# A change to a kernel

A Trainium2 kernel in raw Bass. Each change is traced through the code before it is run; then its result is given, and at the end why.

## The inputs

From the reference program:

~~~python
kernel_name = 'mk_flamingo_gated_d2_seqx_r4_f0cb65'
~~~

The reference program's inputs, by name, type and shape:

~~~text
x: float32 [16, 100, 256]
ctx_1024: float32 [16, 361, 256]
mask_Bx1xSxS2_bk1: bool [16, 1, 100, 361]
g_xattn: float32 [2]
g_ffn: float32 [2]
L0_xattn_Wq: float32 [256, 256]
L0_xattn_bq: float32 [256]
L0_xattn_Wk: float32 [256, 256]
L0_xattn_bk: float32 [256]
L0_xattn_Wv: float32 [256, 256]
L0_xattn_bv: float32 [256]
L0_xattn_Wo: float32 [256, 256]
L0_xattn_bo: float32 [256]
L0_ffn_W_gate_router: float32 [256, 8]
L0_ffn_expert_bias: float32 [8]
L0_ffn_Wg: float32 [8, 256, 192]
L0_ffn_Wu: float32 [8, 256, 192]
L0_ffn_Wd: float32 [8, 192, 256]
L0_ffn_Wg_s: float32 [256, 192]
L0_ffn_Wu_s: float32 [256, 192]
L0_ffn_Wd_s: float32 [192, 256]
L1_xattn_W_q: float32 [256, 256]
L1_xattn_W_k: float32 [256, 256]
L1_xattn_W_v: float32 [256, 256]
L1_xattn_W_o: float32 [256, 256]
L1_xattn_b_o: float32 [256]
L1_ffn_gate_W: float32 [8, 256]
L1_ffn_gate_b: float32 [8]
L1_ffn_wi_W: float32 [1024, 256]
L1_ffn_wi_b: float32 [1024]
L1_ffn_wo_W: float32 [256, 1024]
L1_ffn_wo_b: float32 [256]
L1_ffn_lora_A: float32 [8, 4, 256]
L1_ffn_lora_B: float32 [8, 1024, 4]
~~~

## The kernel

This version passes the check below. Parts that the changes do not touch are left out, as marked.

~~~python
import concourse.bass as bass
from concourse import mybir
from contextlib import ExitStack
F32 = mybir.dt.float32
F32R = mybir.dt.float32r
BF16 = mybir.dt.bfloat16
U8 = mybir.dt.uint8
U32 = mybir.dt.uint32
ALU = mybir.AluOpType
ACT = mybir.ActivationFunctionType
AX = mybir.AxisListType
B, S, S2, D, H = 16, 100, 361, 256, 16
HD = D // H
P = 128
KT = D // P
# ... lines 16 to 18 left out
GT = GB * S
NKT = -(-S2 // P)
KROWS = [min(P, S2 - t * P) for t in range(NKT)]
HQ = 4
NHG = H // HQ
SBANKS = (2, 3)
SBANKS0 = (2, 3, 0, 1)
Q3_AT = (7, 10)
QBANK = (0, 2, 6, 6)
E, F = 8, 192
FTOT = F + E * F
NFT0 = -(-F // P) + E * F // P
# ... lines 31 to 43 left out
def build(nc, io, out):
    ctx = ExitStack()
    with ctx:
        def sb(name, shape, dt=F32):
            return ctx.enter_context(nc.sbuf_tensor(name, shape, dt))
        def sem(name):
            return ctx.enter_context(nc.semaphore(name))
        def dram(name, shape, dt):
            return nc.dram_tensor(name, shape, dt, kind="Internal").ap()
        ps = ctx.enter_context(nc.psum_tensor("ps", [P, 8, 512], F32))
# ... lines 54 to 60 stand in the diff
        bo_b = [sb(f"bo_b{l}", [S, D]) for l in range(2)]
        gates = sb("gates", [P, 4])
        stat = sb("stat", [S, B, 6])
        mean_var = sb("mean_var", [S, B, 2])
        var_eps = sb("var_eps", [S, B])
        rstd = sb("rstd", [S, B])
        neg_half = sb("neg_half", [S, B])
        xn = sb("xn", [S, GB, D])
        xT = sb("xT", [P, KT, B * S])
# ... lines 70 to 74 left out
        s_started = sem("counts_started")
        s_ident = sem("ident_loaded")
        s_bias = sem("key_query_bias_loaded")
        s_const = sem("const_loaded")
        s_x = [sem(f"x_or_router_weights_loaded{g}") for g in range(NG)]
        s_wbc = s_x
        s_wa = [{n: sem(f"attn{l}_w{n}") for n in "kqvo"} for l in range(2)]
        s_wq = [sem(f"wq_scaled{l}") for l in range(2)]
        s_wf = [sem(f"ffn_weights{l}") for l in range(2)]
        s_setup = sem("setup_vec")
        s_gates = sem("gates_ready")
        s_wg = sem("router_and_gate_weights_loaded")
# ... lines 87 to 92 left out
        sn = {n: sem(f"norm_{n}") for n in ("stat", "mv", "veps", "rstd", "xn", "xnT", "xT")}
        sq = [{n: sem(f"q_{n}{u}") for n in ("ready", "q1", "rest1", "q2", "q3", "stored")} for u in range(2)]
        JQ = NG // 2
        AN = ("k_ready", "k1", "k_rest1", "k2", "k3", "v_ready", "v_copied", "bias", "biasT", "s_ready", "max",
              "mhi", "msplit", "mT", "mp", "sT", "exp", "pv", "o_copied", "oT", "rec", "on", "onv", "onT", "onT_copied", "wo",
              "addb", "x")
        sa = [{n: sem(f"a{l}_{n}") for n in AN if l == 0 or n not in ("bias", "biasT", "onv")} for l in range(2)]
# ... lines 100 to 105 stand in the diff
                                          "whi", "wlo", "xh", "xl", "hi", "lo")}
        s1 = {n: sem(f"f1_{n}") for n in ("lgT", "lg_copied", "lg", "rt", "rT", "rT_copied", "h_ready", "h", "y",
                                          "y_copied", "yT", "x", "whi", "wlo", "xh", "xl", "hi", "lo", "rTl")}
        s_ones = sem("ones_kept")
        s_rows = sem("stack_rows_restored")
        s_vones = sem("value_ones_restored")
        s_out = sem("out_stored")
        GA = E1 * R1 + E1
        T = {}
        def overlay(place, *groups):
            base, end = nc.sbuf_base, nc.sbuf_base
            for group in groups:
                with ExitStack() as scope:
                    for name, shape, dt in group:
                        T[name] = scope.enter_context(nc.sbuf_tensor(name, shape, dt))
                    end = max(end, nc.sbuf_base)
            ctx.enter_context(nc.sbuf_tensor(place, [P, (end - base) // 4], F32))
        def asb(name, shape, dt=F32):
            return ctx.enter_context(nc.sbuf_tensor(name, shape, dt))
# ... lines 125 to 139 left out
        overlay("stack_place",
# ... lines 141 to 149 left out
                + [("wih", [P, KT, F1], F32R), ("BTh", [E1 * R1, F1], F32R), ("woh", [P, NFT1, D], F32R),
                   ("rTh", [E1 * R1, B * S], F32R), ("rTl", [E1 * R1, B * S], F32R)])
        kp, kr, lgT, yT, prob, wbc, xh, xl = (T[n] for n in ("kp", "kr", "lgT", "yT", "prob", "wbc", "xh", "xl"))
        qr, qp, gu, hh, hlo, hhi, KS, QS, masku, maskTu, biasq, biasT = (
            [T[f"{n}{p}"] for p in range(2)]
            for n in ("qr", "qp", "gu", "hh", "hlo", "hhi", "KS", "QS", "masku", "maskTu", "biasq", "biasT"))
        V1 = [T[f"V1_{p}"] for p in range(2)]
        wT, wrT = T["wrT"][0:E, :], T["wrT"]
        Wg, Wu, Wd, Wgh, Wuh, Wdh, Wgl, Wul, Wdl = (T[f"W{n}{part}"] for part in ("", "h", "l") for n in "gud")
# ... lines 159 to 165 stand in the diff
        mp = asb("mp", [MROWS * H, S], BF16)
        ident_bf = asb("ident_bf", [P, P], BF16)
        rec = asb("rec", [S, H])
        Wr = asb("Wr", [P, KT, E])
        ebias = asb("ebias", [S, E])
        sc = asb("sc", [S, B, E])
        bsc = asb("bsc", [S, B, E])
        mx8 = asb("mx8", [S, B, 8])
        ix8 = asb("ix8", [S, B, 8], U32)
# ... lines 175 to 190 left out
        def keys(n):
            return KROWS[n]
        def tile_rows0(i):
            return F - P if i == 1 else P
        def scaled(i):
            return sum(1 + (t * P // F != (t * P + P - 1) // F) for t in range(i - 1))
# ... lines 197 to 206 stand in the diff
            def ctx_load(l, n, p, fresh):
                a, d = sa[l], sd
# ... lines 209 to 215 stand in the diff
                    sp.sem_inc(s_held, 1)
                sp.dma_start(masku[p][:, :], io["mask"][n]).then_inc(s_mask[p], 16)
                sp.dma_start(maskTu[p][:, :, :], io["maskT"][n]).then_inc(s_mask[p], 16)
            def k_store(l, n, p, idx):
                a, d = sa[l], sd
                if idx > 0 if isinstance(idx, int) else True:
                    for half in range(2):
                        sp.wait_ge(d["kload"][half][p], 32 * idx)
# ... lines 224 to 233 left out
            def k_load(l, n, p, idx, half, fresh):
                a, d = sa[l], sd
                if half == 0:
                    sp.wait_ge(d["kst"][p], 16 * len(KRUNS) * (idx + 1))
                    sp.sem_inc(s_held, 1)
                if not fresh:
                    sp.wait_ge(a["sT"], START + NKT * NHG * (n - 2) + NKT * NHG // 2 * (half + 1))
# ... lines 241 to 264 left out
            def small_vectors():
                sp.dma_start(bv_b[:, :], io["L0_xattn_bv"].partition_broadcast(S)).then_inc(s_const, 16)
                sp.dma_start(bo_b[0][:, :], io["L0_xattn_bo"].partition_broadcast(S)).then_inc(s_const, 16)
                sp.dma_start(bo_b[1][:, :], io["L1_xattn_b_o"].partition_broadcast(S)).then_inc(s_const, 16)
                sp.dma_start(gates[:, 0:2], io["g_xattn"].partition_broadcast(P)).then_inc(s_const, 16)
                sp.dma_start(gates[:, 2:4], io["g_ffn"].partition_broadcast(P)).then_inc(s_const, 16)
                sp.dma_start(iota8[:, :], io["iota8"].partition_broadcast(S)).then_inc(s_const, 16)
                sp.dma_start(ebias[:, :], io["L0_ffn_expert_bias"].partition_broadcast(S)).then_inc(s_const, 16)
                sp.dma_start(gb_b[:, :], io["L1_ffn_gate_b"].partition_broadcast(S)).then_inc(s_const, 16)
                sp.dma_start(wob[:, :], io["L1_ffn_wo_b"]).then_inc(s_const, 16)
            def ffn0_weights(j):
                if j == 0:
                    sp.dma_start(Wr[:, :, :], io["L0_ffn_W_gate_router"].rearrange("(k p) e -> p k e", p=P)).then_inc(s_wg, 16)
                w, sh, ro = ((Wg, "L0_ffn_Wg_s", "L0_ffn_Wg"), (Wu, "L0_ffn_Wu_s", "L0_ffn_Wu"))[j]
                loaded = (s_wg, s_wf[0])[j]
                sp.dma_start(w[:, :, 0:F], io[sh].rearrange("(k p) f -> p k f", p=P)).then_inc(loaded, 16)
                for k in range(KT):
                    sp.dma_start(w[:, k, F:FTOT].rearrange("p (e f) -> p e f", e=E),
                                 io[ro][:, k * P:(k + 1) * P].rearrange("e p f -> p e f")).then_inc(loaded, 16)
            def later_weights():
                ffn0_weights(1)
                sp.dma_start(Wd[:, 0, :], io["L0_ffn_Wd_s"][0:P]).then_inc(s_wf[0], 16)
                sp.dma_start(Wd[0:F - P, 1, :], io["L0_ffn_Wd_s"][P:F]).then_inc(s_wf[0], 16)
                sp.dma_start(Wd[:, 2:, :], io["L0_ffn_Wd"].rearrange("e f d -> (e f) d").rearrange("(t p) d -> p t d", p=P)).then_inc(s_wf[0], 16)
                for n in "kqvo":
                    sp.dma_start(w_attn[1][n][:, :, :], io[f"L1_xattn_W_{n}"].rearrange("(k p) n -> p k n", p=P)).then_inc(s_wa[1][n], 16)
                sp.dma_start(WgA[:, :, 0:E1 * R1], io["loraAT"].rearrange("(k p) n -> p k n", p=P)).then_inc(s_wf[1], 16)
                sp.dma_start(WgA[:, :, E1 * R1:GA], io["gateT"].rearrange("(k p) n -> p k n", p=P)).then_inc(s_wf[1], 16)
                sp.dma_start(wib[:, :], io["L1_ffn_wi_b"]).then_inc(s_wf[1], 16)
# ... lines 294 to 305 stand in the diff
                if l == 1:
                    sp.wait_ge(sa[0]["x"], START + B)
                ctx_load(l, 0, 0, True)
                if l == 0:
                    x_load()
                ctx_load(l, 1, 1, True)
                if l == 0:
# ... lines 313 to 316 left out
                    sp.wait_ge(s_setup, NSETUP)
                    sp.dma_start(KS[0][SROWS:KSROWS, :], KS[1][SROWS:KSROWS, :]).then_inc(s_rows, 16)
                    sp.dma_start(KS[0][0:SROWS, H * S2:], KS[1][0:SROWS, H * S2:]).then_inc(s_rows, 16)
                    sp.dma_start(scr_ones, KS[1][SROWS:KSROWS, :]).then_inc(s_ones, 16)
                    sp.dma_start(scr_pad, KS[1][0:SROWS, H * S2:]).then_inc(s_ones, 16)
                if l == 1:
                    sp.wait_ge(s0["y"], START + NFT0 * NG)
                    sp.wait_ge(s_ones, 32)
                    for p in range(2):
                        sp.dma_start(KS[p][SROWS:KSROWS, :], scr_ones).then_inc(s_rows, 16)
                        sp.dma_start(KS[p][0:SROWS, H * S2:], scr_pad).then_inc(s_rows, 16)
# ... lines 328 to 332 left out
                sp.wait_ge(sq[0]["stored"], START + 16 * NST * (l * JQ + 1))
# ... lines 334 to 380 left out
        def _(pool):
# ... lines 382 to 454 left out
            def scale_hidden(g):
                for i in range(2, NFT0):
# ... lines 457 to 465 left out
                    else:
                        half = F * (e + 1) - (i - 2) * P
# ... lines 468 to 482 left out
        def _(act):
# ... lines 484 to 487 left out
            act.dma_start(ident[:, :], io["ident"]).then_inc(s_ident, 16)
            act.dma_start(w0[1][:, :, :], io["L0_xattn_Wq"].rearrange("(k p) n -> p k n", p=P)).then_inc(s_wa[0]["q"], 16)
            act.dma_start(w0[2][:, :, :], io["L0_xattn_Wv"].rearrange("(k p) n -> p k n", p=P)).then_inc(s_wa[0]["v"], 16)
            act.dma_start(w0[3][:, :, :], io["L0_xattn_Wo"].rearrange("(k p) n -> p k n", p=P)).then_inc(s_wa[0]["o"], 16)
            act.wait_ge(s_started, 3)
            act.wait_ge(s_bias, 32)
            nc.scalar.activation(bq4[0][:, :], bq4[0][:, :], ACT.Copy, scale=SCALE).then_inc(s_wq[0], 1)
            def norm(p, g):
                act.wait_ge(sn["xnT"], START + GB + B * p + GB * (g + 1))
                bank = NBANKS[p][g]
                nc.scalar.activation(xT[:, :, g * GT:(g + 1) * GT], ps[:, bank:bank + KT, 0:GT], ACT.Copy).then_inc(sn["xT"], 1)
            def scale_q(l):
                act.wait_ge(s_wa[l]["q"], 16)
                nc.scalar.activation(w_attn[l]["q"][:, :, :], w_attn[l]["q"][:, :, :], ACT.Copy, scale=SCALE).then_inc(s_wq[l], 1)
# ... lines 502 to 509 left out
            def q_second(l, g):
                u, j = g % 2, g // 2
                q = sq[u]
                act.wait_ge(q["rest1"], START + KT * (l * JQ + j + 1))
                nc.scalar.activation(qp[u][:, 1, :, :], qr[u][:, :, :], ACT.Copy).then_inc(q["q2"], 1)
            def copy_logits(l, g):
# ... lines 516 to 521 stand in the diff
                    act.wait_ge(d["kst"][stored[0]], 16 * len(KRUNS) * stored[1])
                act.wait_ge(a["k_ready"], START + KT * n + m + 1)
                nc.scalar.activation(kp[:, 0, m, :], ps[:, 4 + m, 0:S2], ACT.Identity, bias=bk[l][:, m:m + 1]).then_inc(a["k1"], 1)
            def k_second(l, n):
                a = sa[l]
                act.wait_ge(a["k_rest1"], START + KT * (n + 1))
                nc.scalar.activation(kp[:, 1, :, :], kr[:, :, :], ACT.Copy).then_inc(a["k2"], 1)
            def v_copy(l, n, p, part):
                a = sa[l]
                act.wait_ge(a["v_ready"], START + 2 * n + part + 1)
                if part == 0:
                    nc.scalar.activation(V1[p][:, 0:2, :, 0:HD],
                                         ps[:, 4, :].rearrange("p (t h e) -> p t h e", t=2, h=H), ACT.Copy).then_inc(a["v_copied"], 1)
                else:
                    nc.scalar.activation(V1[p][0:KROWS[2], 2, :, 0:HD],
                                         ps[0:KROWS[2], 5, 0:D].rearrange("p (h e) -> p h e", h=H), ACT.Copy).then_inc(a["v_copied"], 1)
            def copy_o(l, b):
                a = sa[l]
                act.wait_ge(a["pv"], START + NHG * (b + 2))
                nc.scalar.activation(oT_sb[:, :], ps[:, 6, 0:HQ * S], ACT.Copy).then_inc(a["o_copied"], 1)
            def copy_on(l, b):
                a = sa[l]
                act.wait_ge(a["onT"], START + b + 1)
                nc.scalar.activation(onT[:, :, :], ps[:, 7, 0:KT * S], ACT.Copy).then_inc(a["onT_copied"], 1)
            def exps(l, b, hg, tiles):
                a = sa[l]
                if 0 in tiles:
                    act.wait_ge(a["pv"], START + NHG * b + hg + 1)
                for t in tiles:
                    c = hg * NKT + t
                    act.wait_ge(a["sT"], START + NKT * NHG * b + c + 1)
                    nc.scalar.activation(prob[0:KROWS[t], t, hg, :], ps[0:KROWS[t], c % 2, 0:HQ * S],
                                         ACT.Exp).then_inc(a["exp"], 1)
            def max_load(l, n, p, loaded, bank):
                a, d = sa[l], sd
# ... lines 557 to 559 left out
                nc.scalar.activation(mp[:, :], ps[0:MROWS * H, bank, 0:S], ACT.Copy).then_inc(a["mp"], 1)
                act.wait_ge(a["mp"], START + n + 1)
                act.dma_start(QS[p][SROWS:KSROWS, :, :], mp[:, :]).then_inc(d["mload"][p], 16)
# ... lines 563 to 572 stand in the diff
                        v_copy(l, b + 1, 1 - u, part)
                else:
                    high(ffn[l], *EARLY[l][1][:2])
                    norm(2 * l + 1, 0)
                exps(l, b, 2, range(NKT))
                if not has_b:
                    norm(2 * l + 1, 1)
# ... lines 580 to 593 stand in the diff
                    scale_q(l)
                k_second(l, 0)
                if l == 0:
                    norm(Q0, 0)
                    act.wait_ge(s_setup, NSETUP)
# ... lines 599 to 609 left out
                for m in range(KT):
                    k_first(l, 1, m, (0, l * IB + 1))
                k_second(l, 1)
# ... lines 613 to 616 left out
                if l == 0:
                    act.wait_ge(s_ident, 16)
                    nc.scalar.activation(ident_bf[:, :], ident[:, :], ACT.Copy).then_inc(s_gates, 1)
# ... lines 620 to 629 stand in the diff
                step(l, 1, 1, l * IB, True, True, True, True)
                with act.Fori(1, B // 2 - 2) as i:
                    for u in range(2):
                        step(l, 2 * i + u, u, i + l * IB, True, True, True, True)
# ... lines 634 to 652 left out
            def high(s, dst, src):
                nc.scalar.activation(dst, src, ACT.Copy).then_inc(s["whi"], 1)
            def tokens_high(s, g, ups, count):
                act.wait_ge(s[ups], START + count * g)
                nc.scalar.activation(xh[:, :, :], xT[:, :, bass.ds(g * GT, GT)], ACT.Copy).then_inc(s["xh"], 1)
# ... lines 658 to 663 left out
            def copy_router(part):
                g0, g1 = PARTS[part]
                act.wait_ge(s0["wT"], START + part + 1)
                nc.scalar.activation(wT[:, g0 * GT:g1 * GT].rearrange("e (g n) -> e g n", n=GT), ps[0:E, 4 + g0:4 + g1, 0:GT],
                                     ACT.Copy).then_inc(s0["wT_copied"], 1)
# ... lines 669 to 672 left out
            def hidden_high(i, g):
                rows = tile_rows0(i)
                act.wait_ge(s0["y"], START + NFT0 * g + max(i - 1, 0))
                if i < 2:
                    act.wait_ge(s0["gu"], START + NFT0 * g + i + 1)
                else:
                    act.wait_ge(s0["h"], START + scaled(NFT0 - 1) * g + scaled(i))
                nc.scalar.activation(hhi[i % 2][0:rows, :], hh[i % 2][0:rows, :], ACT.Copy).then_inc(s0["hi"], 1)
            def group0(g, first, last):
                for i in range(NFT0):
                    rows = tile_rows0(i)
                    act.wait_ge(s0["g"], START + NFT0 * g + i + 1)
                    act.wait_ge(s0["gu"], START + NFT0 * g + max(i - 1, 0))
                    nc.scalar.activation(sg[i % 2][0:rows, :], ps[0:rows, i % 2, 0:GT], ACT.Silu).then_inc(s0["silu"], 1)
                    if first and i == 1:
# ... lines 688 to 690 left out
                    if first and i == 5:
                        norm(F0, GE)
                    if first and i == 7:
                        copy_logits(0, GE)
                    if first and i == 8:
# ... lines 696 to 701 stand in the diff
                if not last:
                    tokens_high(s0, g + 1, "u", NFT0)
                act.wait_ge(s0["y"], START + NFT0 * (g + 1))
                nc.scalar.activation(yT[:, :, :], ps[:, 4:4 + KT, 0:GT], ACT.Copy).then_inc(s0["y_copied"], 1)
# ... lines 706 to 710 left out
            act.dma_start(wiT[:, :, :], io["wiT"].rearrange("(k p) n -> p k n", p=P)).then_inc(s_wf[1], 16)
            act.dma_start(woT[:, :, :], io["woT"].rearrange("(t p) n -> p t n", p=P)).then_inc(s_wf[1], 16)
            act.dma_start(BT[:, :], io["loraBT"]).then_inc(s_wf[1], 16)
            attn(1)
            high(s1, woh[:, :, :], woT[:, :, :])
            def copy_lora(part):
                g0, g1 = PARTS[part]
                act.wait_ge(s1["rT"], START + part + 1)
                nc.scalar.activation(rTh[:, g0 * GT:g1 * GT].rearrange("e (g n) -> e g n", n=GT), ps[0:E1 * R1, 4 + g0:4 + g1, 0:GT],
                                     ACT.Copy).then_inc(s1["rT_copied"], 1)
            copy_lora(0)
            def group1(g, first, last):
                for i in range(NFT1):
# ... lines 724 to 727 left out
                    nc.scalar.activation(hhi[i % 2][:, :], hh[i % 2][:, :], ACT.Copy).then_inc(s1["hi"], 1)
# ... lines 729 to 743 left out
            group1(NG - 1, False, True)
        @block.vector
        def _(dve):
# ... lines 747 to 752 stand in the diff
                nc.vector.bn_stats(stat[:, b, :], x_sb[:, b, :]).then_inc(sn["stat"], 1)
            def stats_end(p, b0, b1):
                dve.wait_ge(sn["stat"], START + B * p + b1)
                for b in range(b0, b1):
                    nc.vector.bn_aggr(mean_var[:, b, :], stat[:, b, :]).then_inc(sn["mv"], 1)
            def norm(p, g):
                dve.wait_ge(sn["rstd"], START + NG * p + g + 1)
                if p > 0:
                    dve.wait_ge((sa[0], s0, sa[1])[p - 1]["x"], START + GB * (g + 1))
                for t in range(GB):
                    b = g * GB + t
                    dve.wait_ge(sn["xnT"], START + B * p + b + 1)
                    nc.vector.tensor_scalar(xn[:, t, :], x_sb[:, b, :], mean_var[:, b, 0:1], rstd[:, b:b + 1],
                                            ALU.subtract, ALU.mult).then_inc(sn["xn"], 1)
            def q_rest(l, g):
# ... lines 768 to 770 left out
                for m in range(KT):
                    dve.wait_ge(q["q1"], START + KT * (l * JQ + j) + m + 1)
                    nc.vector.scalar_tensor_tensor(qr[u][:, m, :], ps[:, QBANK[g] + m, 0:GT], bq4[l][:, m:m + 1], qp[u][:, 0, m, :],
                                                   ALU.add, ALU.subtract).then_inc(q["rest1"], 1)
# ... lines 775 to 824 left out
            def lora_low(part):
                g0, g1 = PARTS[part]
                t = slice(g0 * GT, g1 * GT)
# ... lines 828 to 833 stand in the diff
                    dve.wait_ge(a["k3"], START + n)
                dve.wait_ge(a["k1"], START + KT * n + m + 1)
                nc.vector.scalar_tensor_tensor(kr[:, m, :], ps[:, 4 + m, 0:S2], bk[l][:, m:m + 1], kp[:, 0, m, :],
                                               ALU.add, ALU.subtract).then_inc(a["k_rest1"], 1)
            def maxima(l, n, p, h0, h1, banks):
                a = sa[l]
                if h0 == 0:
                    if l == 0:
                        dve.wait_ge(a["bias"], START + n + 1)
                        dve.sem_inc(s_held, 1)
                    dve.wait_ge(a["mT"], START + n)
                    dve.sem_inc(s_held, 1)
                for h in range(h0, h1):
                    if l == 0:
                        dve.wait_ge(a["s_ready"], START + H * n + h + 1)
                        dve.sem_inc(s_held, 1)
                        nc.vector.tensor_tensor_reduce(ps[0:S, banks[h % len(banks)], 0:S2], ps[0:S, banks[h % len(banks)], 0:S2], biasq[p][:, :], 1.0,
                                                       -3.0e38, ALU.add, ALU.max, mx[:, h:h + 1]).then_inc(a["max"], 1)
                    else:
                        dve.wait_ge(a["s_ready"], START + H * n + h + 1)
                        nc.vector.reduce_max(mx[:, h:h + 1], ps[0:S, banks[h % len(banks)], 0:S2], axis=AX.X).then_inc(a["max"], 1)
            def split_max(l, n):
                a = sa[l]
                dve.wait_ge(a["max"], START + H * (n + 1))
# ... lines 858 to 860 left out
                nc.vector.tensor_copy(mxs[:, 0:H], mxb[:, :]).then_inc(a["msplit"], 1)
                nc.vector.scalar_tensor_tensor(mxs[:, H:MROWS * H], mx[:, :], -1.0, mxb[:, :],
                                               ALU.mult, ALU.subtract).then_inc(a["msplit"], 1)
            def divide(l, b):
# ... lines 865 to 870 left out
                dst = on if l == 0 else onv
                nc.vector.tensor_tensor(dst[:, :].rearrange("q (h e) -> q h e", h=H), o[:, :, 0:HD],
                                        bc(rec[:, :].unsqueeze(2), [S, H, HD]), ALU.mult).then_inc(a["on"], 1)
# ... lines 874 to 876 left out
            def add_bias(l, b):
                a = sa[l]
                dve.wait_ge(a["wo"], START + b + 1)
                nc.vector.tensor_tensor(xb[:, :], ps[0:S, 7, D:2 * D], bo_b[l][:, :], ALU.add).then_inc(a["addb"], 1)
# ... lines 881 to 884 left out
                                               ALU.mult, ALU.add).then_inc(a["x"], 1)
                stats(2 * l + 1, b, a["x"], b + 1)
            def step(l, b, u, i, has_o, has_k, has_2, has_b):
# ... lines 888 to 898 stand in the diff
                    maxima(l, b + 1, 1 - u, 9, H, SBANKS)
                    split_max(l, b + 1)
# ... lines 901 to 911 stand in the diff
                    norm(Q0, 0)
                    norm(Q0, 1)
# ... lines 914 to 917 left out
                else:
                    for m in range(KT):
                        k_rest(l, 0, m)
                    q_rest(l, 0)
                    norm(Q1, GE)
                for m in range(KT):
                    k_rest(l, 1, m)
# ... lines 925 to 934 stand in the diff
                    dve.wait_ge(s_gates, 2)
                step(l, 0, 0, l * IB, False, True, True, True)
                step(l, 1, 1, l * IB, True, True, True, True)
                with dve.Fori(1, B // 2 - 2) as i:
                    for u in range(2):
                        step(l, 2 * i + u, u, i + l * IB, True, True, True, True)
# ... lines 941 to 994 left out
            def group0(g, first, last):
                for i in range(NFT0):
                    rows = tile_rows0(i)
                    dve.wait_ge(s0["silu"], START + NFT0 * g + i + 1)
                    dve.wait_ge(s0["u"], START + NFT0 * g + i + 1)
                    if i < 2:
                        dve.wait_ge(s0["y"], START + NFT0 * g)
                        dst = hh[i % 2]
                    else:
                        dve.wait_ge(s0["h"], START + scaled(NFT0 - 1) * g + scaled(max(i - 2, 1)))
                        dst = gu[i % 2]
                    nc.vector.tensor_tensor(dst[0:rows, :], ps[0:rows, 2 + i % 2, 0:GT], sg[i % 2][0:rows, :],
                                            ALU.mult).then_inc(s0["gu"], 1)
                    if first and i == 0:
                        for j, (wrows, t) in enumerate(((P, slice(0, 1)), (F - P, slice(1, 2)), (P, slice(2, NFT0)))):
                            low(s0, 2 * KT + j + 1, Wdl[0:wrows, t, :], Wd[0:wrows, t, :], Wdh[0:wrows, t, :])
                    if i > 0:
                        hidden_low(s0, i - 1, NFT0 * g, tile_rows0(i - 1))
                    if first and i == 3:
# ... lines 1014 to 1019 stand in the diff
                if not last:
                    tokens_low(s0, g + 1)
# ... lines 1022 to 1034 left out
            def group1(g, first, last):
# ... lines 1036 to 1041 left out
                if first:
                    lora_low(1)
                if not last:
# ... lines 1045 to 1047 left out
            with dve.Fori(1, NG - 1) as g:
                group1(g, False, False)
            group1(NG - 1, False, True)
# ... lines 1051 to 1056 stand in the diff
                if before:
                    pe.wait_ge(sn["xT"], START + NG * p + before[-1] + 1)
                for t in range(GB):
                    pe.wait_ge(sn["xn"], START + B * p + GB * g + t + 1)
# ... lines 1061 to 1063 left out
                    x.then_inc(sn["xnT"], 1)
            def project_q(l, g, m):
                q = sq[g % 2]
                if m == 0:
                    pe.wait_ge(sn["xT"], START + NG * 2 * l + (g + 1 if g < 1 + l else NG))
                    if g == 3:
                        pe.wait_ge(sq[0]["rest1"], START + KT * JQ * (l + 1))
# ... lines 1071 to 1074 left out
            def logits(l, g):
# ... lines 1076 to 1080 left out
                pe.wait_ge(sn["xT"], START + NG * (2 * l + 1) + g + 1)
# ... lines 1082 to 1085 left out
                for k in range(KT):
                    x = mm(ps[0:n, LBANK[g], 0:GT], w[:, k, :], xT[:, k, g * GT:(g + 1) * GT], start=k == 0, stop=k == KT - 1)
                x.then_inc(s["lgT"], 1)
            def turn_logits(l, part):
                s, n = ((s0, E), (s1, GA))[l]
                g0, g1 = PARTS[part]
                pe.wait_ge(s["lg_copied"], START + g1)
                for b in range(g0 * GB, g1 * GB):
# ... lines 1094 to 1120 stand in the diff
                a = sa[l]
                if not isinstance(n, int) or H * n + h >= len(banks):
                    pe.wait_ge(a["max"], START + H * n + h + 1 - len(banks))
                mm(ps[0:S, banks[h % len(banks)], 0:S2], QS[p][0:SROWS, h, :], KS[p][0:SROWS, h * S2:(h + 1) * S2],
                   start=True, stop=True).then_inc(a["s_ready"], 1)
            def turn_max(l, n, done, bank):
# ... lines 1127 to 1131 left out
                nc.tensor.transpose(ps[0:MROWS * H, bank, 0:S], mxs[:, :], ident[0:S, 0:S]).then_inc(a["mT"], 1)
            def score_T(l, b, p, hg, t):
                a = sa[l]
                c = hg * NKT + t
                pe.wait_ge(a["exp"], START + NKT * NHG * b + c + 1)
                dst = ps[:, c % 2, 0:HQ * S]
                if l == 0:
                    rows = KROWS[t]
# ... lines 1140 to 1176 left out
            def step(l, b, u, i, has_o, has_k, has_2, has_b):
                a, d = sa[l], sd
                def next_score(h):
                    if has_b:
                        if h % HH == 0:
                            pe.wait_ge(d["kload"][h // HH][1 - u], 32 * (i + u + 1))
                        score(l, b + 1, 1 - u, h, SBANKS)
                next_score(0)
# ... lines 1185 to 1190 stand in the diff
                    pe.wait_ge(a["biasT"], START + b + 1)
# ... lines 1192 to 1197 stand in the diff
                    next_score(4 + t)
                    score_T(l, b, u, 1, t)
                weigh(l, b, u, 0)
# ... lines 1201 to 1203 left out
                if not has_b:
# ... lines 1205 to 1216 left out
                if not has_b:
# ... lines 1218 to 1220 left out
                for t in range(NKT):
                    score_T(l, b, u, 3, t)
                    if t == 1 and has_b:
                        turn_max(l, b + 1, b, 7)
# ... lines 1225 to 1242 stand in the diff
                def queries(g):
                    for m in range(KT):
                        project_q(l, g, m)
                if l == 0:
                    pe.wait_ge(s_setup, NSETUP)
                    norm(Q0, 0)
                    values()
# ... lines 1250 to 1252 left out
                if l == 0:
                    norm(Q0, 2)
                    norm(Q0, 3)
# ... lines 1256 to 1267 stand in the diff
                pe.sem_inc(sa[l]["exp"], 2)
                pe.sem_inc(sa[l]["pv"], NHG)
                for half in range(2):
                    pe.wait_ge(sd["kload"][half][0], 32 * (l * IB + 1))
                for h in range(H):
                    score(l, 0, 0, h, SBANKS0)
# ... lines 1274 to 1276 left out
                for u in range(2):
                    pe.wait_ge(sq[u]["rest1"], START + KT * JQ * (l + 1))
# ... lines 1279 to 1308 left out
            pe.sem_inc(sn["xnT"], GB)
            pe.wait_ge(s_ident, 16)
            attn(0)
            def spread_weights(part):
                g0, g1 = PARTS[part]
                pe.wait_ge(s0["rt"], START + 12 * (part + 1))
# ... lines 1315 to 1324 stand in the diff
                    pe.wait_ge(s0["xl"], START + g + 1)
                pe.wait_ge(s0["silu"], START + NFT0 * g + max(i - 1, 0))
                for k in range(KT):
                    x = split_mm(ps[:, i % 2, 0:GT], (Wgh[:, k, cols], Wgl[:, k, cols]), (xh[:, k, :], xl[:, k, :]),
                                 k == 0, k == KT - 1)
                x.then_inc(s0["g"], 1)
                pe.wait_ge(s0["gu"], START + NFT0 * g + max(i - 1, 0))
                for k in range(KT):
                    x = split_mm(ps[:, 2 + i % 2, 0:GT], (Wuh[:, k, cols], Wul[:, k, cols]), (xh[:, k, :], xl[:, k, :]),
                                 k == 0, k == KT - 1)
                x.then_inc(s0["u"], 1)
            def down0(i, g):
                rows = tile_rows0(i)
                if i == 0:
                    pe.wait_ge(s0["y_copied"], START + g)
                pe.wait_ge(s0["lo"], START + NFT0 * g + i + 1)
                for m in range(KT):
                    cols = slice(m * P, (m + 1) * P)
# ... lines 1343 to 1387 left out
            def up1(i, g):
                cols = slice(i * P, (i + 1) * P)
# ... lines 1390 to 1394 left out
            def lora1(i, g):
                cols, tok = slice(i * P, (i + 1) * P), bass.ds(g * GT, GT)
                split_mm(ps[:, i % 2, 0:GT], (BTh[:, cols], BTl[:, cols]), (rTh[:, tok], rTl[:, tok]),
                         False, True).then_inc(s1["h_ready"], 1)
            def down1(i, g):
# ... lines 1400 to 1402 left out
                for m in range(KT):
                    cols = slice(m * P, (m + 1) * P)
# ... lines 1405 to 1443 left out
def kernel(**inputs):
# ... lines 1445 to 1460 left out
    rows = np.zeros((B, NKT * P, S), mask.dtype)
# ... lines 1462 to 1470 left out
    arrays, io = {}, {}
    for n, v in lay.items():
        v = np.ascontiguousarray(v)
        arrays[f"in_{n}"] = v
        io[n] = nc.dram_tensor(f"in_{n}", v.shape, mybir.dt.from_np(v.dtype), kind="ExternalInput").ap()
# ... lines 1476 to 1479 left out
~~~

## The check

Each version is built for the chip and then run in the instruction-level simulator with its race detector on. The run must end, and the outputs must be finite and agree with the reference within bounds. A version can fail by a data race, a semaphore race, a deadlock, NaN or inf, wrong values, a read of memory that it has not written, or a refusal by the build. The simulator fills memory that was never written with NaN and refuses most reads of bytes that still belong to an earlier tile.

## Change 1, to the kernel above

~~~diff
--- before.py
+++ after.py
@@ -54,7 +54,7 @@
         x_sb = sb("x_sb", [S, B, D])
         ident = sb("ident", [P, P])
         iota8 = sb("iota8", [S, E])
-        w_attn = [{n: sb(f"w{n}{l}", [P, KT, D]) for n in "qkvo"} for l in range(2)]
+        w_attn = [{n: sb(f"w{n}{l}", [P, KT, D]) for n in "qo"} for l in range(2)]
         bq4 = [sb(f"bq4_{l}", [P, KT]) for l in range(2)]
         bk = [sb(f"bk_{l}", [P, KT]) for l in range(2)]
         bv_b = sb("bv_b", [S, D])
@@ -100,6 +100,7 @@
         sd = {n: [sem(f"a_{n}{p}") for p in range(2)] for n in ("ctx", "kst", "mload")}
         sd["kload"] = [[sem(f"a_kload{half}{p}") for p in range(2)] for half in range(2)]
         s_mask = [sem(f"mask_loaded{p}") for p in range(2)]
+        sc_hi, sc_lo = sem("context_hi"), sem("context_lo")
         IB = B // 2
         s0 = {n: sem(f"f0_{n}") for n in ("lgT", "lg_copied", "lg", "sc", "rt", "wT", "wT_copied", "w_stored",
                                           "g", "u", "silu", "gu", "h", "y", "y_copied", "yT", "x",
@@ -159,7 +160,18 @@
         wiT, woT, BT, wih, woh, BTh, wil, wol, BTl = (
             T[n] for n in ("wiT", "woT", "BT", "wih", "woh", "BTh", "wil", "wol", "BTl"))
         rTh, rTl, oT_sb, on, onv, onT, xb = (T[n] for n in ("rTh", "rTl", "oT_sb", "on", "onv", "onT", "xb"))
-        cT = [asb(f"cT{p}", [P, KT, S2]) for p in range(2)]
+        overlay("context_place",
+                [(f"cT{p}", [P, KT, NKT * P], F32) for p in range(2)]
+                + [(f"w{n}{l}", [P, KT, D], F32) for l in range(2) for n in "kv"],
+                [(f"cTl{p}", [P, KT, NKT * P], F32R) for p in range(2)]
+                + [(f"w{n}l{l}", [P, KT, D], F32R) for l in range(2) for n in "kv"])
+        cT, cTl = ([T[f"{n}{p}"] for p in range(2)] for n in ("cT", "cTl"))
+        cTh = [asb(f"cTh{p}", [P, KT, NKT * P], F32R) for p in range(2)]
+        wkvh = {n: asb(f"w{n}h", [P, KT, D], F32R) for n in "kv"}
+        wkvl = [{n: T[f"w{n}l{l}"] for n in "kv"} for l in range(2)]
+        for l in range(2):
+            for n in "kv":
+                w_attn[l][n] = T[f"w{n}{l}"]
         mx = asb("mx", [S, H])
         mxb = asb("mxb", [S, H], BF16)
         mxs = asb("mxs", [S, MROWS * H])
@@ -197,10 +209,13 @@
         def tile_col0(i):
             return i * P if i < 2 else F + (i - 2) * P
         NCONST = 16 * 9
-        NSETUP = 7
+        NSETUP = 9
         s_held = sem("held_waits")
         START = 1
-        COUNTED = [v for d in (sn, *sq, sa[0], s0, sa[1], s1) for v in d.values()]
+        def part_of(l, what):
+            return START + l * (B + 2) + ({"k": 1, "v": 3}[what] if isinstance(what, str) else
+                                          2 if isinstance(what, int) and what == 0 else what + 3)
+        COUNTED = [sc_hi, sc_lo] + [v for d in (sn, *sq, sa[0], s0, sa[1], s1) for v in d.values()]
         block = ctx.enter_context(nc.Block())
         @block.sync
         def _(sp):
@@ -209,7 +224,7 @@
                 if not fresh:
                     sp.wait_ge(a["v_ready"], START + 2 * (n - 1))
                     sp.sem_inc(s_held, 1)
-                sp.dma_start(cT[p][:, :, :], io["ctxT"][n]).then_inc(d["ctx"][p], 16)
+                sp.dma_start(cT[p][:, :, 0:S2], io["ctxT"][n]).then_inc(d["ctx"][p], 16)
             def mask_load(n, p, fresh):
                 if not fresh:
                     sp.wait_ge(sa[0]["biasT"], START + n - 1)
@@ -294,12 +309,11 @@
             def step(l, b, u, i, has_ctx, has_k):
                 if has_k:
                     k_store(l, b + 2, u, i + 1)
-                if has_ctx:
-                    ctx_load(l, b + 3, 1 - u, False)
-                if has_k:
                     for half in range(2):
                         k_load(l, b + 2, u, i + 1, half, False)
                         q_load(l, b + 2, u, half)
+                        if half == 0 and has_ctx:
+                            ctx_load(l, b + 3, 1 - u, False)
                 if l == 0 and has_ctx:
                     mask_load(b + 3, 1 - u, False)
             def attn(l):
@@ -516,6 +530,17 @@
                 s, n = ffn[l], (E, GA)[l]
                 act.wait_ge(s["lgT"], START + g + 1)
                 nc.scalar.activation(lgT[0:n, g * GT:(g + 1) * GT], ps[0:n, LBANK[g], 0:GT], ACT.Copy).then_inc(s["lg_copied"], 1)
+            def ctx_high(l, n, p, idx):
+                act.wait_ge(sd["ctx"][p], 16 * (idx + 1))
+                nc.scalar.activation(cTh[p][:, :, :], cT[p][:, :, :], ACT.Copy).then_inc(sc_hi, 1)
+            def kv_high(l, n):
+                act.wait_ge(s_wa[l][n], 16)
+                nc.scalar.activation(wkvh[n][:, :, :], w_attn[l][n][:, :, :], ACT.Copy).then_inc(sc_hi, 1)
+            def split_first(l):
+                kv_high(l, "k")
+                ctx_high(l, 0, 0, l * IB)
+                kv_high(l, "v")
+                ctx_high(l, 1, 1, l * IB)
             def k_first(l, n, m, stored):
                 a, d = sa[l], sd
                 if m == 0 and stored is not None:
@@ -563,10 +588,15 @@
             def step(l, b, u, i, has_o, has_k, has_2, has_b):
                 exps(l, b, 0, (0,))
                 if has_2:
-                    k_second(l, b + 2)
-                exps(l, b, 0, (1, 2))
+                    k_first(l, b + 2, 0, (1 - u, i + 1 + u))
+                exps(l, b, 0, (1,))
+                if has_2:
+                    k_first(l, b + 2, 1, None)
+                exps(l, b, 0, (2,))
                 if has_o:
                     copy_on(l, b - 1)
+                if has_2:
+                    k_second(l, b + 2)
                 exps(l, b, 1, range(NKT))
                 if has_b:
                     for part in range(2):
@@ -580,14 +610,15 @@
                 exps(l, b, 3, range(NKT))
                 if has_b:
                     max_load(l, b + 1, 1 - u, (u, i + 1), 7)
-                if has_k:
-                    k_first(l, b + 3, 0, (u, i + 2))
                 copy_o(l, b)
                 if has_k:
-                    k_first(l, b + 3, 1, None)
+                    ctx_high(l, b + 3, 1 - u, i + 1 + u)
             def attn(l):
                 if l == 1:
                     act.wait_ge(s0["w_stored"], START + 32)
+                if l == 0:
+                    act.wait_ge(s_setup, NSETUP)
+                    split_first(0)
                 for m in range(KT):
                     k_first(l, 0, m, (1, IB) if l else None)
                 if l == 0:
@@ -620,10 +651,9 @@
                     act.wait_ge(s_const, NCONST)
                     nc.scalar.activation(gates[:, :], gates[:, :], ACT.Tanh).then_inc(s_gates, 1)
                 q_first(l, 2)
-                for m in range(KT):
-                    k_first(l, 2, m, (1, l * IB + 1))
                 q_second(l, 2)
                 max_load(l, 0, 0, (1, IB) if l else None, 0)
+                ctx_high(l, 2, 0, l * IB + 1)
                 q_first(l, 3)
                 q_second(l, 3)
                 step(l, 0, 0, l * IB, False, True, True, True)
@@ -696,6 +726,8 @@
                         scores(1)
                     if first and i == 12:
                         copy_router(1)
+                    if last and i == NFT0 - 2:
+                        split_first(1)
                     if last and i - 1 in NORM_AT:
                         norm(Q1, NORM_AT.index(i - 1))
                 hidden_high(NFT0 - 1, g)
@@ -747,6 +779,8 @@
             nc.vector.memset(bq4[1][:, :], 0.0).then_inc(s_setup, 1)
             nc.vector.memset(bk[1][:, :], 0.0).then_inc(s_setup, 1)
             nc.vector.memset(ps[:, 6, :], 0.0).then_inc(s_setup, 1)
+            for p in range(2):
+                nc.vector.memset(cT[p][:, :, S2:], 0.0).then_inc(s_setup, 1)
             def stats(p, b, done, count):
                 dve.wait_ge(done, START + count)
                 dve.sem_inc(s_held, 1)
@@ -828,6 +862,18 @@
                 dve.wait_ge(s1["rT_copied"], START + part + 1)
                 nc.vector.tensor_tensor(rTl[:, t].rearrange("e (g n) -> e g n", n=GT), ps[0:E1 * R1, 4 + g0:4 + g1, 0:GT],
                                         rTh[:, t].bitcast(F32).rearrange("e (g n) -> e g n", n=GT), ALU.subtract).then_inc(s1["rTl"], 1)
+            def ctx_low(l, n, p):
+                dve.wait_ge(sc_hi, part_of(l, n))
+                nc.vector.tensor_tensor(cTl[p][:, :, :], cT[p][:, :, :], cTh[p][:, :, :].bitcast(F32), ALU.subtract).then_inc(sc_lo, 1)
+            def kv_low(l, n):
+                dve.wait_ge(sc_hi, part_of(l, n))
+                nc.vector.tensor_tensor(wkvl[l][n][:, :, :], w_attn[l][n][:, :, :], wkvh[n][:, :, :].bitcast(F32),
+                                        ALU.subtract).then_inc(sc_lo, 1)
+            def split_first(l):
+                kv_low(l, "k")
+                ctx_low(l, 0, 0)
+                kv_low(l, "v")
+                ctx_low(l, 1, 1)
             def k_rest(l, n, m):
                 a = sa[l]
                 if m == 0:
@@ -888,11 +934,15 @@
                 if has_b:
                     maxima(l, b + 1, 1 - u, 0, 2, SBANKS)
                 if has_2:
-                    k_rest(l, b + 2, 1)
+                    k_rest(l, b + 2, 0)
                 if has_o:
                     divide(l, b - 1)
                 if has_b:
-                    maxima(l, b + 1, 1 - u, 2, 9, SBANKS)
+                    maxima(l, b + 1, 1 - u, 2, 4, SBANKS)
+                if has_2:
+                    k_rest(l, b + 2, 1)
+                if has_b:
+                    maxima(l, b + 1, 1 - u, 4, 9, SBANKS)
                 if has_o:
                     add_bias(l, b - 1)
                 if has_b:
@@ -901,11 +951,12 @@
                 if has_o:
                     add_attention(l, b - 1)
                 if has_k:
-                    k_rest(l, b + 3, 0)
+                    ctx_low(l, b + 3, 1 - u)
             def attn(l):
                 if l == 0:
                     stats_x(0)
                     stats_x(1)
+                    split_first(0)
                     stats_x(2)
                     for m in range(KT):
                         k_rest(l, 0, m)
@@ -925,10 +976,9 @@
                 q_rest(l, 1)
                 maxima(l, 0, 0, 0, 3, SBANKS0)
                 q_rest(l, 2)
-                maxima(l, 0, 0, 3, 8, SBANKS0)
-                k_rest(l, 2, 0)
-                maxima(l, 0, 0, 8, H, SBANKS0)
+                maxima(l, 0, 0, 3, H, SBANKS0)
                 split_max(l, 0)
+                ctx_low(l, 2, 0)
                 q_rest(l, 3)
                 if l == 0:
                     dve.wait_ge(s_const, NCONST)
@@ -1014,6 +1064,8 @@
                         norm(F0, GE)
                     if first and i == 9:
                         route(1)
+                    if last and i == NFT0 - 2:
+                        split_first(1)
                     if last and i + 1 in NORM_AT:
                         norm(Q1, NORM_AT.index(i + 1))
                 hidden_low(s0, NFT0 - 1, NFT0 * g, P)
@@ -1051,6 +1103,10 @@
         @block.tensor
         def _(pe):
             mm = nc.tensor.matmul
+            def split_mm(dst, w_parts, x_parts, first, last):
+                for j, (wp, xp) in enumerate(((0, 0), (0, 1), (1, 0))):
+                    x = mm(dst, w_parts[wp], x_parts[xp], start=first and j == 0, stop=last and j == 2)
+                return x
             def norm(p, g):
                 banks = NBANKS[p]
                 before = [j for j in range(g) if banks[j] == banks[g]]
@@ -1094,27 +1150,28 @@
                     c = (b - g0 * GB) * n
                     x = nc.tensor.transpose(ps[0:S, 6 + part, c:c + n], lgT[0:n, b * S:(b + 1) * S], ident[0:n, 0:n])
                 x.then_inc(s["lg"], 1)
-            def project_k(l, n, p, idx, m):
-                a, d = sa[l], sd
+            def project_k(l, n, p, m):
+                a = sa[l]
                 if m == 0:
-                    pe.wait_ge(d["ctx"][p], 16 * (idx + 1))
+                    pe.wait_ge(sc_lo, part_of(l, n))
                 if isinstance(n, int) and n == 2:
                     pe.wait_ge(a["k_rest1"], START + KT + m + 1)
                 elif not isinstance(n, int) or n > 2:
                     pe.wait_ge(a["v_copied"], START + 2 * (n - 2) + m + 1)
                 elif n == 1:
                     pe.wait_ge(a["v_copied"], START + m + 1)
+                cols = slice(m * P, (m + 1) * P)
                 for k in range(KT):
-                    x = mm(ps[:, 4 + m, 0:S2], w_attn[l]["k"][:, k, m * P:(m + 1) * P], cT[p][:, k, :],
-                           start=k == 0, stop=k == KT - 1)
+                    x = split_mm(ps[:, 4 + m, 0:S2 + S2 % 2], (wkvh["k"][:, k, cols], wkvl[l]["k"][:, k, cols]),
+                                 (cTh[p][:, k, 0:S2 + S2 % 2], cTl[p][:, k, 0:S2 + S2 % 2]), k == 0, k == KT - 1)
                 x.then_inc(a["k_ready"], 1)
             def project_v(l, n, p, t, k, last_k):
                 a = sa[l]
                 if t != 1 and k == 0:
                     pe.wait_ge(a["k_rest1"], START + KT * last_k + t // 2 + 1)
-                dst = ps[0:KROWS[t], 4 + t // 2, (t % 2) * D:(t % 2 + 1) * D]
-                x = mm(dst, cT[p][:, k, t * P:t * P + KROWS[t]], w_attn[l]["v"][:, k, :],
-                       start=k == 0, stop=k == KT - 1)
+                rows = slice(t * P, (t + 1) * P)
+                x = split_mm(ps[:, 4 + t // 2, (t % 2) * D:(t % 2 + 1) * D], (cTh[p][:, k, rows], cTl[p][:, k, rows]),
+                             (wkvh["v"][:, k, :], wkvl[l]["v"][:, k, :]), k == 0, k == KT - 1)
                 if t > 0 and k == KT - 1:
                     x.then_inc(a["v_ready"], 1)
             def score(l, n, p, h, banks):
@@ -1185,6 +1242,8 @@
                 next_score(1)
                 if has_o:
                     turn_o(l, b - 1, b)
+                if has_2:
+                    project_k(l, b + 2, u, 0)
                 next_score(2)
                 next_score(3)
                 if l == 0:
@@ -1192,6 +1251,8 @@
                 pe.wait_ge(d["mload"][u], 16 * (i + 1))
                 for t in range(NKT):
                     score_T(l, b, u, 0, t)
+                    if t == 1 and has_2:
+                        project_k(l, b + 2, u, 1)
                 if has_o:
                     turn_on(l, b - 1)
                 for t in range(NKT):
@@ -1225,18 +1286,13 @@
                 if not has_b:
                     norm(2 * l + 1, 2)
                     logits(l, 1)
-                if has_k:
-                    project_k(l, b + 3, 1 - u, i + 1 + u, 0)
                 weigh(l, b, u, 2)
                 weigh(l, b, u, 3)
-                if has_k:
-                    project_k(l, b + 3, 1 - u, i + 1 + u, 1)
             def attn(l):
-                pe.wait_ge(s_wa[l]["k"], 16)
                 for m in range(KT):
-                    project_k(l, 0, 0, l * IB, m)
+                    project_k(l, 0, 0, m)
                 def values():
-                    pe.wait_ge(s_wa[l]["v"], 16)
+                    pe.wait_ge(sc_lo, part_of(l, "v"))
                     for t in range(NKT):
                         for k in range(KT):
                             project_v(l, 0, 0, t, k, 0)
@@ -1256,12 +1312,10 @@
                 else:
                     values()
                 for m in range(KT):
-                    project_k(l, 1, 1, l * IB, m)
+                    project_k(l, 1, 1, m)
                 queries(1)
                 if l == 1:
                     norm(Q1, GE)
-                for m in range(KT):
-                    project_k(l, 2, 0, 1 + l * IB, m)
                 queries(2)
                 pe.wait_ge(s_wa[l]["o"], 16)
                 pe.wait_ge(sq[1]["rest1"], START + KT * (l * JQ + 1))
@@ -1315,10 +1369,6 @@
                 for b in range(g0 * GB, g1 * GB):
                     x = nc.tensor.transpose(ps[0:E, 4 + b // GB, (b % GB) * S:(b % GB + 1) * S], wtok[:, b, :], ident[0:S, 0:S])
                 x.then_inc(s0["wT"], 1)
-            def split_mm(dst, w_parts, x_parts, first, last):
-                for j, (wp, xp) in enumerate(((0, 0), (0, 1), (1, 0))):
-                    x = mm(dst, w_parts[wp], x_parts[xp], start=first and j == 0, stop=last and j == 2)
-                return x
             def up0(i, g):
                 cols = slice(tile_col0(i), tile_col0(i) + P)
                 if i == 0:
~~~

### Trace

1. Hunks in order.
- `w_attn` loses k and v; two semaphores `sc_hi`, `sc_lo` are added.
- `overlay("context_place", ...)` holds cT/wk/wv in one group and cTl/wkl/wvl in the other. cTh and wkvh are separate. cT grows from 361 to 384 columns.
- NSETUP 7→9; `part_of`; COUNTED gains two entries.
- SP: DMA into `cT[p][:, :, 0:S2]`; in the step, `ctx_load` moves after half 0.
- ACT: `ctx_high`, `kv_high`, `split_first`; k_first for b+2 (was b+3) moves early in the step.
- DVE: two pad memsets, `ctx_low`, `kv_low`, `k_rest` moved.
- PE: `split_mm` moved up; `project_k` and `project_v` use split operands on banks 4 and 5; project_k(b+2) moves to the start of step b.

2. Overlay addresses. Group one is cT0, cT1 (2*384*4 = 3072 bytes each), wk0, wv0, wk1, wv1 (2048 each). Group two has the same order and sizes, so cTl0 sits on cT0 and wkl1 on wk1. Does the low part destroy something still needed? `ctx_low` subtracts cTh from cT and writes the same addresses, element for element. The ACT read of cT precedes it, by `dve.wait_ge(sc_hi, part_of(l, n))`. After that, PE reads only cTh and cTl. The overlap is an intended in-place update.

3. Pad columns 361 to 383. The next DMA fills only 0:S2. The first values come from `memset(cT[p][:, :, S2:], 0.0)`, counted in `s_setup`: seven plus two is nine. ACT does `act.wait_ge(s_setup, NSETUP)` before `split_first(0)`, so cTh's pad is 0. The low pad is 0-0 = 0, left in the shared bytes, so later contexts read 0 there again. DVE's own read of its memset is ordered through s_setup, ACT and sc_hi. The memset and the DMA touch disjoint columns.

4. Counts. ACT order per layer: k, ctx0, v, ctx1, ctx2, then ctx3 to ctx15. `part_of` gives k=1, 0→2, v=3, 1→4, 2→5, 15→18 above START. Layer 1 begins at l*(B+2) = 18, and 16 contexts plus 2 weights is 18. DVE follows the same order for sc_lo: its attn has split_first(0), `ctx_low(l, 2, 0)`, then one per step. The counts agree, each with a single working producer. The START increment's line is left out, but COUNTED includes both names.

5. DMA indices. Step b=0: `ctx_high(l, b + 3, 1 - u, i + 1 + u)` is context 3, p=1, idx 1, the second load on p=1: 32. Step b=1: context 4, p=0, idx 2: 48, the third load. Step b=12 (i=6, u=0): context 15, p=1, idx 7: 128, the eighth. Layer 1 context 1 has idx 8: 144, the ninth. Each matches.

6. Reuse of cT and cTh. Is context n loaded while PE still reads n-2? `sp.wait_ge(a["v_ready"], START + 2 * (n - 1))` covers contexts 0 to n-2, and v is the last reader of its context. `ctx_high` waits on that DMA, so its write to cTh[p] follows as well. For layer 1 the loads follow `sp.wait_ge(sa[0]["x"], START + B)`. The rewrite of wkvh comes in the last FFN group, after ACT waited for `s0["g"]`, whose PE work follows all of layer 0's projections.

7. Banks 4 and 5. New PE order: k0, v0, k1, then step b does k(b+2), v(b+1). For n=2 the preceding writer is k1, and the wait is `k_rest1 >= START + KT + m + 1`: its last reader for that bank. For n=3 (step 1) the preceding writer is v1, copied in step 0; `v_copied >= START + 2*(1) + m + 1` is exactly v1's part m. A middle n=8 in step 6 waits for 12+m+1, which is v6, from step 5. v(b+1) waits on k_rest1 with `last_k`; its caller is left out, but k(b+2) was the previous projection under the old order as well, so the number needed is unchanged. PSUM written-bits: one start per group, and split_mm starts only at j==0 of k=0.

8. Does the moved k stage make a cycle? PE: scores 0 and 1, turn_o, k(m=0), scores 2 and 3, score_T t=0, t=1, k(m=1), t=2. ACT: exp 0, k_first 0, exp 1, k_first 1, exp 2, copy_on, k_second. DVE: maxima 0-1, k_rest 0, divide, maxima 2-3, k_rest 1, maxima 4-8.
- DVE's k_rest 0 waits on ACT after exp 0, which needs score_T t=0, after scores 2 and 3; these need only max 0 and 1, done already.
- score_T t=2 needs exp 0 (exp is primed by 2). k_first 1 needs k(m=1), issued before t=2.
- copy_on needs turn_on, which needs divide; score 4 needs max 2, which precedes k_rest 1. k_second needs k_rest 1, which needs k_first 1.
No loop closes in the printed lines; Pool's step is left out and unchanged, and still takes k_rest(b+2,1) from the same step.

9. kp reuse: `k_first(l, b + 2, 0, (1 - u, i + 1 + u))`. Step 0 waits for store 1 on parity 1, context 1. Step 1 (u=1, i=0) waits for 2 stores on parity 0, contexts 0 and 2. Step 2 (i=1) waits for 2 on parity 1, contexts 1 and 3. All are n-1, whose `k_store` SP issues one step earlier.

10. SP order. ctx_load(b+3) waits for v(b+1), produced in PE step b; PE needs half 1 of k_load(b+2) only in step b+1. ACT's end-of-step wait for ctx(b+3) needs SP past half 0, which needs sT of two head groups and the kst of b+2, from k_second earlier in ACT's step. It closes.

11. Start-up and layer change. Layer 0: ACT waits for setup, weights and two contexts; SP issues those contexts before its own s_setup wait. Layer 1: `split_first(1)` at `i == NFT0 - 2` on ACT waits only on DMAs, and DVE waits only on ACT. What SP does between the layers is left out. The removed PE waits on s_wa k, v and ctx are replaced by sc_lo, which implies them.

12. Operand legality. Both matmul operands are F32R. Moving widths are 362 and 256, stationary 128 columns, output at most 512 fp32 in one bank, as the Trainium skill's PSUM page requires. `project_v` now writes all 128 rows from zero-padded columns; v_copy reads only KROWS. Column 361 of cTh/cTl is written. The dropped low*low term is tiny. In SBUF, 24576 bytes replace 13968 per partition, up 10608; the total cannot be formed from the printed lines.

13. Weighing: no fault found. The riskiest new access is the in-place cTl write beside the DMA reload, closed by `sp.wait_ge(a["v_ready"], START + 2 * (n - 1))` and the sc_hi wait. Remaining doubt is space and the left-out SP and Pool lines. The forecast is that it passes.

Verdict before the run: it passes the check (chance of passing: 84 in 100).

### Result

The version read memory that it had not written, or went out of bounds.

~~~text
RuntimeError: Attempt to read data for sbuf tensor cT0 (id: 98) accessed memory that's potentially conflicting with
  - cTl0 (line 121, 
~~~

## Trying a fix

The message, cut after "(line 121, ", refuses a read of `cT0` because bytes in it belong to `cTl0`, which `overlay("context_place", ...)` puts at the same address. Context 0 is sound: the DMA fills 0:361, the memset fills 361:384, and `ctx_low` then writes all 384 columns as `cTl0`. Context 2 reuses p=0, but its DMA writes only `cT[p][:, :, 0:S2]`, so 23 columns per k still belong to `cTl0`. `ctx_high(l, 2, 0, ...)` reads all 384 columns, and `ctx_low` does too. These full-width accesses set off the fault; p=1 has it from context 3. The zeros must stay where the matmuls read them, in `cTh` and `cTl`, without a new read through `cT`. Clearing `cT` each time would need another wait for the matmuls, so narrowing later splits is the smaller cure.

~~~diff
--- before.py
+++ after.py
@@ -216,4 +216,6 @@
             return START + l * (B + 2) + ({"k": 1, "v": 3}[what] if isinstance(what, str) else
                                           2 if isinstance(what, int) and what == 0 else what + 3)
+        def split_cols(l, n):
+            return NKT * P if l == 0 and isinstance(n, int) and n < 2 else S2
         COUNTED = [sc_hi, sc_lo] + [v for d in (sn, *sq, sa[0], s0, sa[1], s1) for v in d.values()]
         block = ctx.enter_context(nc.Block())
@@ -533,5 +535,6 @@
             def ctx_high(l, n, p, idx):
                 act.wait_ge(sd["ctx"][p], 16 * (idx + 1))
-                nc.scalar.activation(cTh[p][:, :, :], cT[p][:, :, :], ACT.Copy).then_inc(sc_hi, 1)
+                w = split_cols(l, n)
+                nc.scalar.activation(cTh[p][:, :, 0:w], cT[p][:, :, 0:w], ACT.Copy).then_inc(sc_hi, 1)
             def kv_high(l, n):
                 act.wait_ge(s_wa[l][n], 16)
@@ -865,5 +868,6 @@
             def ctx_low(l, n, p):
                 dve.wait_ge(sc_hi, part_of(l, n))
-                nc.vector.tensor_tensor(cTl[p][:, :, :], cT[p][:, :, :], cTh[p][:, :, :].bitcast(F32), ALU.subtract).then_inc(sc_lo, 1)
+                w = split_cols(l, n)
+                nc.vector.tensor_tensor(cTl[p][:, :, 0:w], cT[p][:, :, 0:w], cTh[p][:, :, 0:w].bitcast(F32), ALU.subtract).then_inc(sc_lo, 1)
             def kv_low(l, n):
                 dve.wait_ge(sc_hi, part_of(l, n))
~~~

Contexts 0 and 1 of layer 0 still split 384 columns and leave zero pads in `cTh` and `cTl`. Every later split, layer 1 included, touches only the 361 columns its DMA wrote, so `cT` never reads a byte owned by `cTl`, and nothing overwrites the pads. Counts and space do not change. The slices now skip 23 columns between k blocks, a small legality risk. The larger risk is a fault in the reordered steps that this early stop hid. Chance of passing: 77 in 100.

The patched version passed the check.

The run confirms that the refused read is gone and that the check finds no fault behind it in the reordered steps. Both splits were narrowed together, so neither hunk is proven alone, and the patched version was not run on a chip. The patch only quiets the check: the matmuls get the same values with and without it, and it adds no wait and gives up no part of the change. The try said that clearing `cT` would need another wait for the matmuls. A clear placed after ACT's wait on `sd["ctx"]` would not, because that DMA is itself issued after the `v_ready` wait or, for layer 1's contexts 0 and 1, after the wait on `sa[0]["x"]`; only the clear's own write would have to be waited for before the split reads it. The overlaid k and v weights have no pad, and each printed load of them fills its whole tensor, so they need no such mending; the load of layer 0's k weights is left out.

## Why change 1 failed

The deciding rule is in the stated check: most reads of bytes that still belong to an earlier tile are refused, whatever value they hold. Before the change, `cT` had its own place and exactly S2 columns, so each reload renewed every byte that the projections read.

By the code the pad holds 0 - 0 = 0, so a chip would read the same zeros. Only the checker objects, and the repair satisfies its ownership rule without changing a value.

The trace in hindsight. Step 3 went wrong. It reached the very bytes and closed with "left in the shared bytes, so later contexts read 0 there again". That settles the value and assumes that the value is enough, while the stated check also asks which tile owns the bytes.

Step 2 called the overlap "an intended in-place update". That holds for layer 0's contexts 0 and 1, whose every column was written as cT beforehand, and was not tested on the first reload. Step 13 therefore closed its riskiest access with waits, though the fault is not one of order.

The recounts agree: `part_of` up to 18 above START in layer 0, the printed DMA counts up to 144, and 24576 against 13968 bytes. The patched version keeps these waits and this order and passes.

To carry over. When two tensors are overlaid and one is rewritten in place as the other, compare the columns that each reload writes with the columns that the next read takes under the same name. Bytes left out of the reload still belong to the other tensor for this checker, even when their value is right.
